# A change to a kernel

A Trainium2 kernel in Tile for eight cores. Each change is traced through the code before it is run; then its result is given, and at the end why.

## The inputs

From the reference program:

~~~python
kernel_name = 'mk_conv_seq_d1_conv_nchw256_r2_31b3e3'
_drawn_inputs = setup_float32
def setup_float32(seed: int=0):
    np.random.seed(seed)
    _w = jnp.asarray
    def _rec_inputs():
        import jax
        import jax.numpy as jnp
        _gk = jax.random.key(0)
        x = 7.22e-05 + 1 * jax.random.normal(jax.random.fold_in(_gk, 1), (8, 128, 32, 32), jnp.float32)
        return x
    x = _rec_inputs()
    def _L0_conv_setup():
        import jax, jax.numpy as jnp
        import numpy as np
        BN_EPS = 1e-05
        key = jax.random.key(0)
        ks = jax.random.split(key, 8)
        B, C, H, W = (8, 128, 32, 32)
        Ci = 64
        s_in = 1.0 / np.sqrt(C)
        s_int = 1.0 / np.sqrt(Ci)
        return {'x': jax.random.normal(ks[0], (B, C, H, W), jnp.float32), 'w_g': jax.random.normal(ks[1], (Ci, C), jnp.float32) * s_in, 'b_g': jnp.zeros((Ci,), jnp.float32), 'w_theta': jax.random.normal(ks[2], (Ci, C), jnp.float32) * s_in, 'b_theta': jnp.zeros((Ci,), jnp.float32), 'w_phi': jax.random.normal(ks[3], (Ci, C), jnp.float32) * s_in, 'b_phi': jnp.zeros((Ci,), jnp.float32), 'w_out': jax.random.normal(ks[4], (C, Ci), jnp.float32) * s_int, 'b_out': jnp.zeros((C,), jnp.float32), 'bn_gamma': jnp.ones((C,), jnp.float32), 'bn_beta': jnp.zeros((C,), jnp.float32), 'bn_mean': jnp.zeros((C,), jnp.float32), 'bn_var': jnp.ones((C,), jnp.float32)}
    _L0_conv_all = _L0_conv_setup()
    _L0_conv_in = {k: v for k, v in _L0_conv_all.items() if k in ('w_g', 'b_g', 'w_theta', 'b_theta', 'w_phi', 'b_phi', 'w_out', 'b_out', 'bn_gamma', 'bn_beta', 'bn_mean', 'bn_var')}
    del _L0_conv_all
    return {'x': x, 'L0_conv_w_g': _L0_conv_in['w_g'], 'L0_conv_b_g': _L0_conv_in['b_g'], 'L0_conv_w_theta': _L0_conv_in['w_theta'], 'L0_conv_b_theta': _L0_conv_in['b_theta'], 'L0_conv_w_phi': _L0_conv_in['w_phi'], 'L0_conv_b_phi': _L0_conv_in['b_phi'], 'L0_conv_w_out': _L0_conv_in['w_out'], 'L0_conv_b_out': _L0_conv_in['b_out'], 'L0_conv_bn_gamma': _L0_conv_in['bn_gamma'], 'L0_conv_bn_beta': _L0_conv_in['bn_beta'], 'L0_conv_bn_mean': _L0_conv_in['bn_mean'], 'L0_conv_bn_var': _L0_conv_in['bn_var']}
def setup_float32(seed=0):
    import zlib
    import numpy as np
    out = dict(_drawn_inputs(seed))
    spreads = {'L0_conv_b_g': (0.0, 0.1),
     'L0_conv_b_theta': (0.0, 0.1),
     'L0_conv_b_phi': (0.0, 0.1),
     'L0_conv_b_out': (0.0, 0.1),
     'L0_conv_bn_gamma': (1.0, 0.2),
     'L0_conv_bn_beta': (0.0, 0.1),
     'L0_conv_bn_mean': (0.0, 0.1),
     'L0_conv_bn_var': (1.0, 0.2)}
    factors = {}
    for name, (base, spread) in spreads.items():
        noise = np.random.default_rng([zlib.crc32(name.encode()), seed]).standard_normal(out[name].shape)
        drawn = base * np.exp(spread * noise) if base else spread * noise
        out[name] = jnp.asarray(drawn.astype(out[name].dtype))
    for name, factor in factors.items():
        out[name] = (out[name] * factor).astype(out[name].dtype)
    return out
def setup_inputs():
    return {k: jnp.asarray(v).astype(jnp.bfloat16) for k, v in setup_float32(0).items()}
~~~

## The kernel

This version passes the check below.

~~~python
import concourse.bass as bass
import concourse.tile as tile
from concourse import masks, mybir
from concourse.libnrt import get_dma_mask_from_physical, logical_to_physical_core_id
from concourse.libnrt import CoreAddress
F32 = mybir.dt.float32
BF16 = mybir.dt.bfloat16
ACT = mybir.ActivationFunctionType
ALU = mybir.AluOpType
ET = mybir.EngineType
N = 1024
NB = 8
PIECES = [(0, 256), (256, 256), (512, 256), (768, 256)]
SHIFT = 30.0
def input_shard_spec():
    return {"x": (("core_a", "core_b", "hbm"), None, None, None)}
def _rank0_route(arm):
    base = arm.logical - arm.logical % 8
    me = arm.pa.phys
    phys = logical_to_physical_core_id(base % 128, arm.node_id_4)
    dst = CoreAddress.from_physical(phys)
    return dict(pid=dst.pnc, routing_id=dst.rid, dma_engine_mask=get_dma_mask_from_physical(me, phys))
def kernel(tc, ins, outs):
    nc = tc.nc
    out = outs[0]
    p = "L0_conv_"
    col = lambda name: ins[p + name][:].rearrange("(p o) -> p o", o=1)
    with (
        tc.sbuf_pool(name="const", bufs=1) as cp,
        tc.sbuf_pool(name="work", bufs=2) as wp,
        tc.psum_pool(name="ps", bufs=2) as pp,
    ):
        wth = cp.tile([64, 128], BF16, name="wth")
        wph = cp.tile([64, 128], BF16, name="wph")
        wg = cp.tile([64, 128], BF16, name="wg")
        wout = cp.tile([128, 64], BF16, name="wout")
        x = cp.tile([128, N], BF16, name="x")
        bth = cp.tile([64, 1], BF16, name="bth")
        bg = cp.tile([64, 1], BF16, name="bg")
        vecs = {k: cp.tile([128, 1], BF16, name="v_" + k) for k in ("b_out", "bn_gamma", "bn_beta", "bn_mean", "bn_var")}
        xin = ins["x"][0].rearrange("c h w -> c (h w)")
        nc.sync.dma_start(out=wth[:], in_=ins[p + "w_theta"][:, :])
        nc.sync.dma_start(out=wph[:], in_=ins[p + "w_phi"][:, :])
        nc.sync.dma_start(out=x[:, 0:128], in_=xin[:, 0:128])
        nc.sync.dma_start(out=x[:, 128:N], in_=xin[:, 128:N])
        nc.sync.dma_start(out=wout[:], in_=ins[p + "w_out"][:, :])
        nc.gpsimd.dma_start(out=bth[:], in_=col("b_theta"))
        nc.gpsimd.dma_start(out=wg[:], in_=ins[p + "w_g"][:, :])
        nc.sync.dma_start(out=bg[:], in_=col("b_g"))
        for k in ("bn_var", "bn_gamma", "bn_mean", "b_out", "bn_beta"):
            nc.sync.dma_start(out=vecs[k][:], in_=col(k))
        warm = cp.tile([128, 512], BF16, name="warm")
        nc.vector.memset(warm[:], 0.0)
        ident = cp.tile([128, 128], BF16, name="ident")
        masks.make_identity(nc, ident[:])
        half = cp.tile([128, 1], F32, name="half")
        nc.gpsimd.memset(half[:], -0.5)
        gp = cp.tile([128, NB, 129], BF16, name="gp")
        nc.gpsimd.memset(gp[:, :, 128:129], 1.0)
        every = [cp.tile([128, NB, w], BF16, name=f"every{i}") for i, (lo, w) in enumerate(PIECES)]
        mine = [cp.tile([128, w], BF16, name=f"mine{i}") for i, (lo, w) in enumerate(PIECES)]
        inv = cp.tile([128, 1], F32, name="inv")
        e0 = cp.tile([128, 1], F32, name="e0")
        e = cp.tile([128, 1], F32, name="e")
        xe = cp.tile([128, N], F32, name="xe")
        a = cp.tile([128, 128], BF16, name="a")
        u = cp.tile([128, 1], F32, name="u")
        t = cp.tile([128, N], BF16, name="t")
        wosT = cp.tile([64, 128], BF16, name="wosT")
        g2 = cp.tile([128, 128], BF16, name="g2")
        prs = {}
        zs = {}
        zns = {}
        def heat(name, *widths):
            d = pp.tile([128, max(widths)], F32, name=f"heat_{name}", tag="st")
            for w in widths:
                nc.tensor.matmul(d[:, 0:w], warm[:, 0:128], warm[:, 0:w], start=True, stop=True)
        def t_mm(lo, hi, tag):
            t_ps = pp.tile([128, hi - lo], F32, name=f"t_ps{lo}", tag=tag)
            nc.tensor.matmul(t_ps[:], a[:], x[:, lo:hi], start=True, stop=True)
            return t_ps
        def t_add(t_ps, lo, hi):
            nc.vector.tensor_scalar(t[:, lo:hi], t_ps[:], u[:], None, ALU.add)
        def score_mm(i, s, lo, hi, base=0):
            for m in range(lo, hi):
                nc.tensor.matmul(s[:, m - base, :], x[:, m * 128:(m + 1) * 128], t[:, i * 128:(i + 1) * 128], start=True, stop=True)
        def new_scores(i):
            prs[i] = wp.tile([128, NB, 128], BF16, name=f"p{i}", tag="p", bufs=3)
            return pp.tile([128, NB, 128], F32, name=f"s{i}", tag="st")
        def expo(i, s):
            nc.scalar.activation(prs[i][:], s[:], ACT.Exp, bias=-SHIFT)
        def scores(i):
            s = new_scores(i)
            score_mm(i, s, 0, NB)
            expo(i, s)
        def values(i):
            z = pp.tile([128, 129], F32, name=f"z{i}", tag="z")
            for m in range(NB):
                nc.tensor.matmul(z[:], prs[i][:, m, :], gp[:, m, :], start=(m == 0), stop=(m == NB - 1))
            zn = wp.tile([128, 128], BF16, name=f"zn{i}", tag="zn")
            r = wp.tile([128, 1], F32, name=f"r{i}", tag="r")
            nc.vector.reciprocal(r[:], z[:, 128:129])
            nc.vector.tensor_scalar(zn[:], z[:, 0:128], r[:], None, ALU.mult)
            zns[i] = zn
        def finish(i):
            o = pp.tile([128, 128], F32, name=f"o{i}", tag="ot")
            nc.tensor.matmul(o[:], zns[i][:], ident[:], start=True, stop=True)
            lo = i * 128
            k = max(j for j, (l, w) in enumerate(PIECES) if l <= lo)
            off = lo - PIECES[k][0]
            nc.vector.scalar_tensor_tensor(mine[k][:, off:off + 128], o[:], inv[:], xe[:, lo:lo + 128], ALU.mult, ALU.add)
        with tc.manual_schedule(engines={ET.PE, ET.Activation, ET.DVE}):
            heat("load", *([512] * 5))
            a_ps = pp.tile([128, 128], F32, name="a_ps", tag="ot")
            nc.tensor.matmul(a_ps[:], wth[:], wph[:], start=True, stop=True)
            nc.vector.tensor_copy(a[:], a_ps[:])
            heat("fold", 512)
            t0 = pp.tile([128, 128], F32, name="t0", tag="ot")
            nc.tensor.matmul(t0[:], a[:], x[:, 0:128], start=True, stop=False)
            nc.tensor.matmul(t0[:], wph[:], bth[:].to_broadcast([64, 128]), start=False, stop=True)
            nc.vector.tensor_copy(t[:, 0:128], t0[:])
            u_ps = pp.tile([128, 1], F32, name="u_ps", tag="ot")
            nc.tensor.matmul(u_ps[:], wph[:], bth[:], start=True, stop=True)
            nc.vector.tensor_copy(u[:], u_ps[:])
            heat("first", 256)
            wosT_ps = pp.tile([64, 128], BF16, name="wosT_ps", tag="ot")
            nc.tensor.transpose(wosT_ps[:], wout[:], ident[:])
            nc.scalar.copy(wosT[:], wosT_ps[:])
            t1 = t_mm(128, 512, "st")
            t_add(t1, 128, 512)
            prs[0] = wp.tile([128, NB, 128], BF16, name="p0", tag="p", bufs=3)
            for h in range(2):
                sh = pp.tile([128, 4, 128], F32, name=f"s0_{h}", tag="z")
                score_mm(0, sh, 4 * h, 4 * h + 4, 4 * h)
                nc.scalar.activation(prs[0][:, 4 * h:4 * h + 4, :], sh[:], ACT.Exp, bias=-SHIFT)
                if h == 0:
                    g2_ps = pp.tile([128, 128], F32, name="g2_ps", tag="ot")
                    nc.tensor.matmul(g2_ps[:], wg[:], wosT[:], start=True, stop=True)
                    nc.vector.tensor_copy(g2[:], g2_ps[:])
            scores(1)
            for h in range(2):
                g_ps = pp.tile([128, 4, 128], F32, name=f"g_ps{h}", tag="ot")
                for k in range(4):
                    m = 4 * h + k
                    nc.tensor.matmul(g_ps[:, k, :], x[:, m * 128:(m + 1) * 128], g2[:], start=True, stop=True)
                nc.vector.tensor_copy(gp[:, 4 * h:4 * h + 4, 0:128], g_ps[:])
            scores(2)
            t2 = t_mm(512, 1024, "ot")
            e_ps = pp.tile([128, 1], F32, name="e_ps", tag="ot")
            nc.tensor.matmul(e_ps[:], wosT[:], bg[:], start=True, stop=True)
            nc.vector.tensor_copy(e0[:], e_ps[:])
            t_add(t2, 512, 1024)
            nc.gpsimd.tensor_scalar(inv[:], vecs["bn_var"][:], 1e-5, None, ALU.add)
            nc.gpsimd.tensor_tensor(inv[:], inv[:], half[:], ALU.pow)
            nc.gpsimd.tensor_tensor(inv[:], inv[:], vecs["bn_gamma"][:], ALU.mult)
            nc.gpsimd.tensor_tensor(e[:], vecs["b_out"][:], vecs["bn_mean"][:], ALU.subtract)
            nc.gpsimd.tensor_tensor(e[:], e[:], e0[:], ALU.add)
            nc.gpsimd.tensor_tensor(e[:], e[:], inv[:], ALU.mult)
            nc.gpsimd.tensor_tensor(e[:], e[:], vecs["bn_beta"][:], ALU.add)
            for i in range(NB):
                if 3 <= i + 2 < NB:
                    scores(i + 2)
                values(i)
                if i < 4:
                    lo = i * 256
                    nc.vector.tensor_scalar(xe[:, lo:lo + 256], x[:, lo:lo + 256], e[:], None, ALU.add)
                if i > 0:
                    finish(i - 1)
            finish(NB - 1)
        with tc.collective(replica_groups=[list(range(8))], shared_outs=[ev[:] for ev in every], sems=len(PIECES)) as cc:
            for arm in tc.SwitchCoreId([ET.Pool, ET.SP], n=128):
                rank = arm.logical % 8
                route = _rank0_route(arm)
                for k, (lo, w) in enumerate(PIECES):
                    if rank and k < 3:
                        cc.remote_dma(every[k][:, rank, :], mine[k][:], remote_sem=cc.sems[k], **route)
                    if rank and k == 3:
                        for h in range(0, w, 128):
                            cc.remote_dma(every[k][:, rank, h:h + 128], mine[k][:, h:h + 128], remote_sem=cc.sems[k], **route)
                if rank == 0:
                    cc.wait_entry_barrier(synchronizes=[])
                    inc = 0
                    for r in range(1, 8):
                        src = logical_to_physical_core_id((arm.logical - rank + r) % 128, arm.node_id_4)
                        inc += get_dma_mask_from_physical(src, arm.pa.phys).bit_count()
                    for k, (lo, w) in enumerate(PIECES):
                        cc.wait_inc(cc.sems[k], inc * (1 + (k == 3)), acquire=[every[k][:]])
                        flat = out.rearrange("b c h w -> c b (h w)")
                        nc.sync.dma_start(out=flat[:, 0, lo:lo + w], in_=mine[k][:])
                        nc.sync.dma_start(out=flat[:, 1:NB, lo:lo + w], in_=every[k][:, 1:NB, :])
~~~

## The check

Each version is built for the chip and then run in the instruction-level simulator with its race detector on. The run must end, and the outputs must be finite and agree with the reference within bounds. A version can fail by a data race, a semaphore race, a deadlock, NaN or inf, wrong values, a read of memory that it has not written, or a refusal by the build. The simulator fills memory that was never written with NaN and refuses most reads of bytes that still belong to an earlier tile. Tile gives a tile its slot at its first write; tiles of one tag take their slots in the order in which the code first writes them, while other ready work may be reordered; a deadlock over slots is found when the kernel is built. The race detector takes semaphore waits and drains, with what follows from them, as order. Queue order serves between TensorE's matmuls and transposes, except in the row-tile case below; on another engine it does not order a compute instruction's write after an earlier compute instruction's read, whatever the distance. It also counts as data races, when nothing orders them, two engines on one PSUM bank and 32-partition quadrant, reads included; two matmuls from different row tiles of one tiling mode into one bank and quadrant; and two Pool instructions in which different Q7 cores both read or both write the same 16 partitions, the cores being counted from each operand's start partition. A wait on an engine's compute instruction covers its earlier compute instructions. Most reads of SBUF or PSUM bytes last written under another tensor's name are refused, padding included.

## Change 1, to the kernel above

~~~diff
--- before.py
+++ after.py
@@ -30,8 +30,8 @@
         tc.sbuf_pool(name="work", bufs=2) as wp,
         tc.psum_pool(name="ps", bufs=2) as pp,
     ):
-        wth = cp.tile([64, 128], BF16, name="wth")
-        wph = cp.tile([64, 128], BF16, name="wph")
+        wth = cp.tile([128, 128], BF16, name="wth")
+        wph = cp.tile([128, 128], BF16, name="wph")
         wg = cp.tile([64, 128], BF16, name="wg")
         wout = cp.tile([128, 64], BF16, name="wout")
         x = cp.tile([128, N], BF16, name="x")
@@ -39,16 +39,21 @@
         bg = cp.tile([64, 1], BF16, name="bg")
         vecs = {k: cp.tile([128, 1], BF16, name="v_" + k) for k in ("b_out", "bn_gamma", "bn_beta", "bn_mean", "bn_var")}
         xin = ins["x"][0].rearrange("c h w -> c (h w)")
-        nc.sync.dma_start(out=wth[:], in_=ins[p + "w_theta"][:, :])
-        nc.sync.dma_start(out=wph[:], in_=ins[p + "w_phi"][:, :])
+        def load_twice(dst, src):
+            nc.sync.dma_start(
+                out=dst[:].rearrange("(r i) c -> r i c", r=2), in_=src.unsqueeze(0).to_broadcast([2, *src.shape])
+            )
+        load_twice(wth, ins[p + "w_theta"][:, :])
+        load_twice(wph, ins[p + "w_phi"][:, :])
         nc.sync.dma_start(out=x[:, 0:128], in_=xin[:, 0:128])
-        nc.sync.dma_start(out=x[:, 128:N], in_=xin[:, 128:N])
-        nc.sync.dma_start(out=wout[:], in_=ins[p + "w_out"][:, :])
-        nc.gpsimd.dma_start(out=bth[:], in_=col("b_theta"))
+        nc.sync.dma_start(out=bth[:], in_=col("b_theta"))
+        nc.sync.dma_start(out=x[:, 128:512], in_=xin[:, 128:512])
+        nc.sync.dma_start(out=x[:, 512:N], in_=xin[:, 512:N])
+        nc.gpsimd.dma_start(out=wout[:], in_=ins[p + "w_out"][:, :])
         nc.gpsimd.dma_start(out=wg[:], in_=ins[p + "w_g"][:, :])
-        nc.sync.dma_start(out=bg[:], in_=col("b_g"))
         for k in ("bn_var", "bn_gamma", "bn_mean", "b_out", "bn_beta"):
             nc.sync.dma_start(out=vecs[k][:], in_=col(k))
+        nc.sync.dma_start(out=bg[:], in_=col("b_g"))
         warm = cp.tile([128, 512], BF16, name="warm")
         nc.vector.memset(warm[:], 0.0)
         ident = cp.tile([128, 128], BF16, name="ident")
@@ -112,22 +117,21 @@
         with tc.manual_schedule(engines={ET.PE, ET.Activation, ET.DVE}):
             heat("load", *([512] * 5))
             a_ps = pp.tile([128, 128], F32, name="a_ps", tag="ot")
-            nc.tensor.matmul(a_ps[:], wth[:], wph[:], start=True, stop=True)
+            nc.tensor.matmul(a_ps[:], wth[0:64, :], wph[0:64, :], start=True, stop=True)
             nc.vector.tensor_copy(a[:], a_ps[:])
             heat("fold", 512)
             t0 = pp.tile([128, 128], F32, name="t0", tag="ot")
             nc.tensor.matmul(t0[:], a[:], x[:, 0:128], start=True, stop=False)
-            nc.tensor.matmul(t0[:], wph[:], bth[:].to_broadcast([64, 128]), start=False, stop=True)
+            nc.tensor.matmul(t0[:], wph[0:64, :], bth[:].to_broadcast([64, 128]), start=False, stop=True)
             nc.vector.tensor_copy(t[:, 0:128], t0[:])
             u_ps = pp.tile([128, 1], F32, name="u_ps", tag="ot")
-            nc.tensor.matmul(u_ps[:], wph[:], bth[:], start=True, stop=True)
+            nc.tensor.matmul(u_ps[:], wph[0:64, :], bth[:], start=True, stop=True)
             nc.vector.tensor_copy(u[:], u_ps[:])
-            heat("first", 256)
+            t1 = t_mm(128, 256, "st")
+            t_add(t1, 128, 256)
             wosT_ps = pp.tile([64, 128], BF16, name="wosT_ps", tag="ot")
             nc.tensor.transpose(wosT_ps[:], wout[:], ident[:])
             nc.scalar.copy(wosT[:], wosT_ps[:])
-            t1 = t_mm(128, 512, "st")
-            t_add(t1, 128, 512)
             prs[0] = wp.tile([128, NB, 128], BF16, name="p0", tag="p", bufs=3)
             for h in range(2):
                 sh = pp.tile([128, 4, 128], F32, name=f"s0_{h}", tag="z")
@@ -138,6 +142,8 @@
                     nc.tensor.matmul(g2_ps[:], wg[:], wosT[:], start=True, stop=True)
                     nc.vector.tensor_copy(g2[:], g2_ps[:])
             scores(1)
+            t3 = t_mm(256, 512, "st")
+            t_add(t3, 256, 512)
             for h in range(2):
                 g_ps = pp.tile([128, 4, 128], F32, name=f"g_ps{h}", tag="ot")
                 for k in range(4):
@@ -172,11 +178,8 @@
                 rank = arm.logical % 8
                 route = _rank0_route(arm)
                 for k, (lo, w) in enumerate(PIECES):
-                    if rank and k < 3:
-                        cc.remote_dma(every[k][:, rank, :], mine[k][:], remote_sem=cc.sems[k], **route)
-                    if rank and k == 3:
-                        for h in range(0, w, 128):
-                            cc.remote_dma(every[k][:, rank, h:h + 128], mine[k][:, h:h + 128], remote_sem=cc.sems[k], **route)
+                    for h in range(0, w if rank else 0, 128):
+                        cc.remote_dma(every[k][:, rank, h:h + 128], mine[k][:, h:h + 128], remote_sem=cc.sems[k], **route)
                 if rank == 0:
                     cc.wait_entry_barrier(synchronizes=[])
                     inc = 0
@@ -184,7 +187,7 @@
                         src = logical_to_physical_core_id((arm.logical - rank + r) % 128, arm.node_id_4)
                         inc += get_dma_mask_from_physical(src, arm.pa.phys).bit_count()
                     for k, (lo, w) in enumerate(PIECES):
-                        cc.wait_inc(cc.sems[k], inc * (1 + (k == 3)), acquire=[every[k][:]])
+                        cc.wait_inc(cc.sems[k], inc * (w // 128), acquire=[every[k][:]])
                         flat = out.rearrange("b c h w -> c b (h w)")
                         nc.sync.dma_start(out=flat[:, 0, lo:lo + w], in_=mine[k][:])
                         nc.sync.dma_start(out=flat[:, 1:NB, lo:lo + w], in_=every[k][:, 1:NB, :])
~~~

### Trace

1. The hunks in order.
 - `wth` and `wph` grow from [64,128] to [128,128] BF16 in the const pool.
 - `load_twice` replaces the two weight loads. Destination view `"(r i) c -> r i c", r=2`, source broadcast to [2,64,128].
 - `bth` moves to the sync queue, `wout` to gpsimd and `bg` to the end. The `x` tail splits at column 512.
 - The matmuls for `a_ps`, `t0` and `u_ps` take `[0:64, :]` slices.
 - `heat("first", 256)` goes. `t1` becomes columns 128:256 and moves ahead of the transpose.
 - `t3` (256:512, tag "st") is added after `scores(1)`.
 - Remote sends go in 128-column halves for all four pieces, and the wait becomes `inc * (w // 128)`.

2. Sizes. Each weight tile still costs 256 bytes per partition, since 64 partitions already reserved those bytes on all 128. No new pool tag appears, so space does not move.

3. Split `x` loads. The columns 0:128, 128:512 and 512:1024 cover 0:1024 with no gap. `score_mm` for block 0 reads all eight column groups of `x`, and tile dependencies hold it behind all three loads. `bth`, `wout` and `bg` are still each loaded once, under the same names. The queue change alone leaves no unwritten byte there.

4. PSUM tags. "st" slots are sized by [128,8,128] F32, 4 KiB, so two slots take four banks. "z" peaks at 2 KiB and "ot" at 2 KiB ([128,512] F32), two banks each. The total is eight banks, as before. The first writes of "st" run heat_load, heat_fold, t128, s1, t256, s2. Slots alternate 0,1,0,1,0 as far as t256. `t256` needs slot 0, whose tile t128 was read by the earlier `t_add`. `s2` needs slot 0 or slot 1, whose tiles t256 and s1 are read by `t_add(t3, 256, 512)` and `expo(1)`, both already issued. Can the manual order make a cycle here? Each release is by an instruction earlier in the code, so no.

5. Columns of `t`. `scores(1)` reads 128:256, written by `t_add(t1, 128, 256)`. `scores(2)` reads 256:384 and `scores(3)` reads 384:512, both written by `t_add(t3, 256, 512)` ahead of them. `scores(4)` through `scores(7)` read 512:1024, from t2 as before. `u` is copied out before the first `t_add`. The moved t1 reads only `a` and `x`, both available.

6. "ot" and "z" order. a_ps, t0, u_ps, wosT_ps, g2_ps, g_ps0, g_ps1, t2, e_ps, then the o tiles, is unchanged. Removing `heat("first", 256)` leaves no reader without its data, because its output was never read.

7. Semaphore counts. w is 256, so `range(0, 256, 128)` gives h = 0 and 128, two sends per piece for each rank 1 to 7, and no send for rank 0. The wait is `inc * 2` on each `cc.sems[k]`. Before, pieces 0 to 2 sent once and waited for `inc * 1`, while piece 3 sent twice and waited for `inc * 2`. The sums agree for k = 0, a middle k and k = 3. The two halves write disjoint columns, and rank 0 reads `every[k]` only after the full count. One semaphore serves both halves, but the wait asks for all their increments, so no early pass exists.

8. The sliced matmuls. `wth[0:64, :]` against `wph[0:64, :]` contracts 64 rows starting at partition 0, giving [128,128]. `bth` also starts at partition 0 with 64 rows. Shapes and row tile match, so legality holds. What remains is who writes partitions 0 to 63 of both tiles.

9. That writer is `out=dst[:].rearrange("(r i) c -> r i c", r=2)`. With a row of 128 elements the destination pattern is r: step 64 rows, count 2; i: step one row, count 64; c: step 1, count 128. Could r and i fold back into a single 128-partition dim? The destination alone is uniform, but whether it is folded no printed line shows; the source has step 0 over r and 128 over i, so that side cannot be folded. The printed lines issue the three-dim form from `nc.sync`.

10. The Trainium skill's page on DMA bandwidth and descriptors says that an SBUF-side pattern whose non-leading dim steps whole partitions builds and runs but mis-addresses: the partition comes from dim 0 only, and later steps run on within that partition's row. It exempts only a destination walked through a DGE shape register, and no printed line asks for one.

11. By that rule r = 0 lands in partition 0 and r = 1 in partition 64. For i = 0 the row fills bytes 0 to 255 of `wth` at partition 0. For i = 1 the write goes to bytes 256 to 511 of partition 0, past the tile's 256-byte row. For i = 63 it ends at byte 16383. So 63 of the 64 rows leave the tile into later allocations, and partitions 1 to 63 of `wth` receive nothing. `wph` fares the same.

12. First consequence. `matmul(a_ps[:], wth[0:64, :], wph[0:64, :])` reads partitions 0 to 63, of which 1 to 63 were never written. Stray bytes in neighbouring tiles at partitions 0 and 64 may also collide with their own loads, a possible data race. The out-of-tile access and unwritten read do not depend on schedule.

13. Weighing. The sends, tags and columns close by counting. The doubled load does not close: under the DMA rule its middle dim steps partitions, and the first fold matmul meets unwritten rows. The doubt is whether lowering or the simulator treats this view as flat rows, in which case every other change holds. The forecast is a read of unwritten memory or an access out of bounds.

Verdict before the run: it reads memory that it has not written, or goes out of bounds (chance of passing: 40 in 100).

### Result

The version read memory that it had not written, or went out of bounds.

~~~text
concourse.bass_interp.WorkerFailure: Worker process crashed during simulation: 2 (exit code 1), 4 (exit code 1), 5 (exit code 1), 6 (exit code 1), 7 (exit code 1), 8 (exit code 1)
Worker 2 raised ValueError: wth_103: access pattern [[8192, 2], [1, 8192]] at element offset 0, with 2-byte elements, spans bytes [0, 16384) of each partition, counted from the tensor's first byte there, but the tensor's bytes there are [0, 256). On trn2 a run past the end does not wrap into the next partition: it lands on whatever is allocated after the tensor in the same one. Keep the access inside the tensor, or allocate one tensor that covers the whole range
(The other workers' errors are in this exception's `raised`, and on stderr.)
~~~

## Trying a fix

Steps 9 to 11 found this fault. For `wth`, the message's [[8192, 2], [1, 8192]] is 64 rows of 128 elements run together, hence 16384 bytes against 256. Each copy must take its 64 partitions from dim 0; two plain loads in `load_twice` do that for `wph` too.

~~~diff
--- before.py
+++ after.py
@@ -41,7 +41,6 @@
         xin = ins["x"][0].rearrange("c h w -> c (h w)")
         def load_twice(dst, src):
-            nc.sync.dma_start(
-                out=dst[:].rearrange("(r i) c -> r i c", r=2), in_=src.unsqueeze(0).to_broadcast([2, *src.shape])
-            )
+            for r in range(2):
+                nc.sync.dma_start(out=dst[64 * r:64 * r + 64, :], in_=src)
         load_twice(wth, ins[p + "w_theta"][:, :])
         load_twice(wph, ins[p + "w_phi"][:, :])
~~~

Each load now names 64 partitions in dim 0 and 256 bytes in each, so both halves of `wth` and `wph` are written inside their tiles. Two more DMAs join the sync queue, on disjoint partitions, and the space total stays. A fault hidden behind the crash could sit in the `t3` slot order or the halved sends, but the order gives no cycle and two sends per piece match `inc * 2`. A pass is likely. Chance of passing: 90 in 100.

The patched version passed the check.

The run confirms that four plain loads, two per weight, are accepted, and that the moved `t1`, the added `t3` and the halved sends hold in the simulator; the patched version was not run on a chip. The patch cures the fault and keeps the doubled weights, giving up only the single DMA per weight. The run does not test the values in rows 64 to 127, since no printed line reads them.

## Why change 1 failed

The partitions of an SBUF operand of a DMA come from dim 0 alone, and later steps are applied inside that partition's row; the Trainium skill's page on DMA bandwidth and descriptors states it. Before the change, `out=wth[:]` and `out=wph[:]` had their 64 partitions in dim 0. The view in `load_twice` left only `r` there and made `i` a later dim that steps whole rows. That page reports that a transfer with such a later dim builds, runs and lands in unrelated SBUF bytes, measured on trn2; this kernel was not run on a chip.

The trace in hindsight. The forecast was right, by the real cause. Steps 9 to 11 decided it, and they hold: the view's partition-stepping middle dim, the dim-0 rule, and the run past the end of the row.

Step 4's slots hold on a recount: t128 and then t256 take slot 0, and s1 takes slot 1.

The doubt in step 13 about flat rows is settled for the simulator. The possible race in step 12 was not reached. The tag, column and send counts also stand in the patched version, which passed.

To carry over. When a DMA gains a rearranged SBUF-side view, write out its steps: if any dim after the first steps whole rows with a count above 1, its steps stay in one partition and leave the tile's row, unless the destination is walked through a DGE shape register. Multiply the run out in bytes and compare it with the tile's bytes per partition.
